# Two-layer vision transformer with a routed sixteen-expert feed-forward layer

A Trainium2 kernel in raw Bass, and a series of changes to it. Each change is traced through the code, then its result is given.

The kernel runs 32 images of 38 tokens through patch embedding, two attention layers with a tanh feed-forward step between them, and a sixteen-expert layer, with explicit semaphores between the engines. A common `tasks` list drives the PE, ScalarE and VectorE; matmul results pass through PSUM buffers such as the two halves `G` of `bank3`, counted by `g_full` and `g_free`. Normalised tiles, those of the expert layer apart, travel through the ring `xn` of `XNB` = 4 slots, and attention values through the three slots of `Vb`. Tokens are scattered by expert into `xbuf`, and the expert loops on PE, ScalarE, VectorE and Pool alternate between two buffers b, ordered by `hid_full`, `hid_act`, `hid_dve`, `y_full`, `y_ready` and `y_stored`. Pool gathers the expert rows back, and VectorE adds them to `h` for the store.

## The inputs

The reference program's inputs, by name, type and shape:

~~~text
x: float32 [32, 3, 96, 96]
cls_tok: float32 [1, 1, 256]
L0_tok_cls_token: float32 [1, 1, 256]
L0_tok_cls_pos_embedding: float32 [1, 1, 256]
L0_tok_ln1_g: float32 [768]
L0_tok_ln1_b: float32 [768]
L0_tok_W: float32 [768, 256]
L0_tok_bias: float32 [256]
L0_tok_ln2_g: float32 [256]
L0_tok_ln2_b: float32 [256]
L0_attn_w_attn: float32 [768, 256]
L0_attn_w_proj: float32 [256, 256]
L0_ffn_weight: float32 [256, 256]
L0_ffn_aux_weight1: float32 [256, 256]
L0_ffn_aux_weight2: float32 [256, 256]
L0_ffn_bias: float32 [256]
L1_attn_Wq: float32 [256, 256]
L1_attn_bq: float32 [256]
L1_attn_Wk: float32 [256, 256]
L1_attn_bk: float32 [256]
L1_attn_Wv: float32 [256, 256]
L1_attn_bv: float32 [256]
L1_attn_Wo: float32 [256, 256]
L1_attn_bo: float32 [256]
L1_attn_head_mask: float32 [16]
L1_ffn_Wg: float32 [256, 16]
L1_ffn_bg: float32 [16]
L1_ffn_W1: float32 [16, 256, 1024]
L1_ffn_b1: float32 [16, 1024]
L1_ffn_W2: float32 [16, 1024, 256]
L1_ffn_b2: float32 [16, 256]
~~~

## The kernel

This version passes the check below. Parts that the changes do not touch are left out, as marked.

~~~python
from contextlib import ExitStack
import numpy as np
import concourse.bass as bass
from concourse import mybir
F32 = mybir.dt.float32
BF16 = mybir.dt.bfloat16
U32 = mybir.dt.uint32
ALU = mybir.AluOpType
ACT = mybir.ActivationFunctionType
AX = mybir.AxisListType
NIMG, CH, IMG, PATCH, DIM = 32, 3, 96, 16, 256
HP = IMG // PATCH
SEQ = HP * HP + 2
NTOK = NIMG * SEQ
HEADS, HD = 16, 16
KC = DIM // 128
PC = CH * PATCH * PATCH // 128
TILE_IMGS = 3
TROWS = TILE_IMGS * SEQ
TILES = -(-NIMG // TILE_IMGS)
GROUP_IMGS = 6
GCOLS = GROUP_IMGS * SEQ
GROUPS = -(-NIMG // GROUP_IMGS)
PAIRS = NIMG // 2
PCOLS = 2 * SEQ
BROW = 64
PROWS = BROW + SEQ
HSTART = [0, 3, 6, 9, 12, 13]
VW = HD + 1
EXP, HID = 16, 1024
HC = HID // 128
CAP = -(-NTOK // EXP)
ECOLS = 96
XNB = 4
SLOTS = 4
EPS = 1e-5
MAGIC = 12582912.0
NEG = -1.0e30
DROP = 65536.0
WEIGHTS = ["L0_ffn_weight", "L0_ffn_aux_weight1", "L1_attn_Wq", "L1_attn_Wk", "L1_attn_Wv", "L1_attn_Wo"]
INS = ["x", "cls_tok", "L0_tok_cls_token", "L0_tok_cls_pos_embedding", "L0_tok_ln1_g", "L0_tok_ln1_b",
# ... lines 42 to 45 left out
def constants():
# ... lines 47 to 64 left out
    pos = np.tile(one, (TILE_IMGS, 1)).astype(np.float32)
    s = np.arange(TROWS) % SEQ
    kinds = np.stack([s >= 2, s == 0, s == 1], 1).astype(np.float32)
    return {"k_ident": np.eye(128, dtype=np.float32), "k_head": head, "k_block": block,
            "k_causal": causal.reshape(128, 8 * SEQ), "k_upto": upto, "k_iota": iota, "k_pos": pos, "k_kinds": kinds}
def rows(t):
    return min(TROWS, NTOK - t * TROWS)
def cols(t):
    return slice(t * TROWS, t * TROWS + rows(t))
def gcols(g):
    return slice(g * GCOLS, min((g + 1) * GCOLS, NTOK))
def bc(ap, axis, n):
    v = ap.unsqueeze(axis)
    shape = list(v.shape)
    shape[axis] = n
    return v.to_broadcast(shape)
def order():
    at = []
    last = lambda t: min((TILE_IMGS * t + TILE_IMGS - 1) // 2, PAIRS - 1)
# ... lines 84 to 106 left out
def tower(nc, i, k, out):
# ... lines 108 to 126 left out
    xbuf = nc.dram_tensor("expert_in", [NTOK, DIM], F32, kind="Internal").ap()
    ybuf = nc.dram_tensor("expert_out", [NTOK, DIM], F32, kind="Internal").ap()
    with ExitStack() as ctx:
        def sb(name, shape, dt=F32):
            return ctx.enter_context(nc.sbuf_tensor(name, shape, dt))
        def sem(name):
            return ctx.enter_context(nc.semaphore(name))
        def carve(arena, sizes):
            at, found = 0, []
            for s in sizes:
                found.append(arena[:, at:at + s])
                at += s
            return found
        XW = CH * PATCH * IMG
# ... lines 141 to 152 left out
        P = P_.rearrange("p (b h n) -> p b h n", b=2, h=HEADS)
# ... lines 154 to 234 left out
        bank = [ctx.enter_context(nc.psum_tensor(f"bank{b}", [128, 1024], F32)) for b in range(4)]
# ... lines 236 to 239 left out
        G = [bank[3][:, 0:512], bank[3][:, 512:1024]]
# ... lines 241 to 264 left out
        dve_done, act_done, pool_done = sem("dve_done"), sem("act_done"), sem("pool_done")
        def chain(eng, s):
            count = [0]
            def link(ins):
                count[0] += 1
                ins.then_inc(s, 1)
                eng.wait_ge(s, count[0])
            return link
        def x_uses():
            return [("x", u, kc, w3) for u in range(2) for kc in range(PC) for w3 in range(2)]
        start = [("T", "qkv0"), ("T", "qkv1"), ("T", "qkv2"), ("T", "proj"), ("T", WEIGHTS[1]), ("T", WEIGHTS[0]),
# ... lines 276 to 289 left out
        xnv = [v[0:96, :].rearrange("p (w n) -> p w n", w=HP) for v in (xn0, x0)]
        def empty_ring(eng, op, link, u):
            n = start_at[u]
            b = n % 6
# ... lines 294 to 307 left out
            ins.then_inc(ring_free[b], 1)
        def g_use(n):
            return n % 2, n // 2
        def emptied(eng, n):
            b, g = g_use(n)
            eng.wait_ge(g_free[b], g + 1)
        block = ctx.enter_context(nc.Block())
        @block.sync
        def _(sp):
            sp.dma_start(ident[:, :], k["k_ident"]).then_inc(l_ident, 16)
            def images(u):
                for c in range(CH):
                    sp.dma_start(xs[u][0:96, c * PATCH * IMG:(c + 1) * PATCH * IMG],
                                 i["x"][16 * u:16 * u + 16, c].rearrange("b (y r) w -> b y (r w)", y=HP)).then_inc(l_x[u][c], 16)
            images(0)
            sp.dma_start(attn_nat, i["L0_attn_w_attn"].rearrange("(o p) n -> p o n", p=128)).then_inc(l_nat[0], 16)
            sp.dma_start(proj_nat, i["L0_attn_w_proj"].rearrange("(o p) n -> p o n", p=128)).then_inc(l_nat[0], 16)
            sp.dma_start(b1n[:, :], i["L1_ffn_b1"].rearrange("e (c p) -> (e c) p", p=128)).then_inc(l_nat[0], 16)
            sp.dma_start(causf, k["k_causal"]).then_inc(l_nat[0], 16)
            images(1)
            for j, names in ((1, ["L0_ffn_weight", "L0_ffn_aux_weight1", "L0_ffn_aux_weight2"]), (2, WEIGHTS[2:4]), (3, WEIGHTS[4:6])):
                for w in names:
                    sp.dma_start(a2 if w == "L0_ffn_aux_weight2" else nat[w], i[w].rearrange("(o p) n -> p o n", p=128)).then_inc(l_nat[j], 16)
            sp.wait_ge(zeroed, 1)
            sp.dma_start(xbuf[0:10 * TROWS, :].rearrange("(t p) n -> p t n", p=TROWS), xnd[:, 0:10, :]).then_inc(l_zero, 16)
            sp.dma_start(xbuf[10 * TROWS:NTOK, :], xnd[0:rows(10), 10, :]).then_inc(l_zero, 16)
            emptied(sp, uses[("tok", 0, TILES - 1)])
            sp.wait_ge(start_done, 2)
            for s in range(SLOTS):
                sp.dma_start(w1s[s], i["L1_ffn_W1"][s].rearrange("(k p) n -> p k n", p=128)).then_inc(w1_here[s], 16)
                sp.dma_start(w2s[s], i["L1_ffn_W2"][s].rearrange("(c p) n -> p c n", p=128)).then_inc(w2_here[s], 16)
            with sp.Fori(1, EXP // SLOTS) as it:
                for s in range(SLOTS):
                    sp.wait_ge(w1_used[s], it)
                    sp.dma_start(w1s[s], i["L1_ffn_W1"][bass.ds(it * SLOTS + s, 1)].rearrange("e (k p) n -> p (e k) n", p=128)).then_inc(w1_here[s], 16)
                    sp.wait_ge(y_full[s % 2], it * (SLOTS // 2) + s // 2 - 1)
                    sp.dma_start(w2s[s], i["L1_ffn_W2"][bass.ds(it * SLOTS + s, 1)].rearrange("e (c p) n -> p (e c) n", p=128)).then_inc(w2_here[s], 16)
            out_rows = out.rearrange("b s n -> (b s) n")
            for t in range(TILES):
                sp.wait_ge(final_ready, t + 1)
                sp.dma_start(out_rows[cols(t), :], h[0:rows(t), t, :]).then_inc(stored, 16)
            sp.wait_ge(stored, 16 * TILES)
        @block.gpsimd
        def _(pool):
            link = chain(pool, pool_done)
            eng = nc.gpsimd
# ... lines 354 to 370 left out
            pool.dma_start(gateW[:, :, :], i["L1_ffn_Wg"].rearrange("(k p) n -> p k n", p=128)).then_inc(l_bias, 16)
            eng.memset(xnd[:, :, :], 0.0).then_inc(zeroed, 1)
            eng.memset(oh[:, :, :], 0.0)
            eng.memset(idf[:, :], 0.0)
            eng.memset(se[:, :], 1.0)
            link(eng.memset(xT.rearrange("p k (b s) -> p k b s", s=SEQ)[:, :, :, 0:2], 0.0))
            for u in range(2):
# ... lines 378 to 382 left out
                if u == 0:
                    pool.wait_ge(l_tok, 48)
                    eng.tensor_tensor(tokWg, tokW, bc(g1[:, :, :], 3, DIM), ALU.mult).then_inc(tokw_ready, 1)
            pool.wait_ge(l_bias, 16 * 20)
            link(eng.tensor_tensor(clsB[:, 1, :], clsB[:, 1, :], clsB[:, 2, :], ALU.add))
# ... lines 388 to 427 left out
            for t in range(TILES):
                eng.indirect_dma_start(out=xbuf, out_offset=bass.IndirectOffsetOnAxis(ap=sloti[0:rows(t), t:t + 1], axis=0),
                                       in_=xnd[0:rows(t), t, :], in_offset=None, bounds_check=NTOK - 1, oob_is_err=False).then_inc(scattered, 16)
            eng.memset(xeT[:, :, :, CAP:ECOLS], 0.0).then_inc(pad_zero, 1)
            pool.wait_ge(scattered, 16 * TILES)
# ... lines 433 to 437 left out
            with pool.Fori(0, EXP // 2 - 1) as it:
                for b in range(2):
                    pool.wait_ge(y_ready[b], it + 1)
                    pool.dma_start(ybuf[bass.ds((it * 2 + b) * CAP, CAP), :], ysb[0:CAP, b, :]).then_inc(y_stored[b], 16)
                    pool.dma_start(b2B[0:CAP, b, :], i["L1_ffn_b2"][bass.ds(it * 2 + b + 2, 1), :].rearrange("e n -> (e n)").partition_broadcast(CAP)
                                   ).then_inc(b2_here[b], 16)
            for b in range(2):
                pool.wait_ge(y_ready[b], EXP // 2)
                pool.dma_start(ybuf[(EXP - 2 + b) * CAP:(EXP - 1 + b) * CAP, :], ysb[0:CAP, b, :]).then_inc(y_stored[b], 16)
            for b in range(2):
                pool.wait_ge(y_stored[b], 16 * EXP // 2)
            for t in range(TILES):
                eng.indirect_dma_start(out=xnd[0:rows(t), t, :], out_offset=None, in_=ybuf,
                                       in_offset=bass.IndirectOffsetOnAxis(ap=sloti[0:rows(t), t:t + 1], axis=0),
                                       bounds_check=NTOK - 1, oob_is_err=False).then_inc(gathered[t], 16)
        @block.tensor
        def _(pe):
            mm, tr = nc.tensor.matmul, nc.tensor.transpose
            pe.wait_ge(l_ident, 16)
            for u in start:
# ... lines 458 to 483 left out
                elif u[0] == "bias":
                    pe.wait_ge(l_tok, 48)
                    for j in range(PC):
                        f, c = j % 2, j // 2
                        ins = mm(ring[b][0:TROWS, 0:DIM], be1[:, f, c:c + 1].to_broadcast([128, TROWS]), tokW[:, f, c, :], start=j == 0, stop=j == PC - 1)
                elif u[0] == "x":
                    _, half, kc, w3 = u
# ... lines 491 to 493 left out
                ins.then_inc(ring_full[b], 1)
            def take(n):
                b, m = g_use(n)
                if m:
                    pe.wait_ge(g_free[b], m)
                return G[b], g_full[b]
            done = {"v": 0, "s": 0, "pt": 0, "pv": 0, "ot": 0, "lnt": 0}
            for kind, l, n in tasks:
                done[kind] = done.get(kind, 0) + 1
                m = done[kind]
                if kind == "tok":
                    if n == 0:
                        pe.wait_ge(tokw_ready, 1)
                        for b in range(6):
                            pe.wait_ge(ring_free[b], ring_total[b])
                    ps, full = take(uses[(kind, l, n)])
                    for j in range(PC):
                        mm_ = mm(ps[0:rows(n), 0:DIM], xT[:, j, cols(n)], tokWg[:, j % 2, j // 2, :], start=j == 0, stop=j == PC - 1)
                    mm_.then_inc(full, 1)
                elif kind == "lnt":
                    pe.wait_ge(xn_ready, m)
                    ps, full = take(uses[(kind, l, n)])
                    src = xnd[:, n, :] if l == 3 else xn[:, (m - 1) % XNB, :]
                    for kc in range(KC):
                        ins = tr(ps[:, kc * TROWS:kc * TROWS + rows(n)], src[0:rows(n), kc * 128:kc * 128 + 128], ident[0:rows(n), 0:rows(n)])
                    ins.then_inc(full, 1)
                elif kind == "qk":
                    for t in range(2 * n, min(2 * n + 2, TILES)):
                        emptied(pe, uses[("lnt", 2 * l, t)])
                    if m == 1:
                        pe.wait_ge(quant_ready, 1)
                    w = wqkvT if l else qkvT
                    width = gcols(n).stop - gcols(n).start
                    for j in range(2):
                        ps, full = take(uses[(kind, l, n)] + j)
                        for oc in range(KC):
                            for kc in range(KC):
                                ins = mm(ps[:, oc * width:(oc + 1) * width], w[:, kc, j * DIM + oc * 128:j * DIM + oc * 128 + 128], xnT[:, kc, gcols(n)],
                                         start=kc == 0, stop=kc == KC - 1)
                        ins.then_inc(full, 1)
                elif kind == "v":
                    pe.wait_ge(rep_ready, m)
                    if m > 1:
                        pe.wait_ge(vb_ready, m - 1)
                    w = wqkvT if l else qkvT
                    for a in range(2):
                        for kc in range(KC):
                            ins = mm(Vp[0:TROWS, a * DIM:(a + 1) * DIM], xnT3[:, n % 2, a, kc, :], w[:, kc, 2 * DIM:3 * DIM],
                                     start=kc == 0, stop=kc == KC - 1)
                    ins.then_inc(v_full, 1)
                elif kind == "s":
# ... lines 545 to 549 left out
                    for f in range(2):
                        o = Sp[:, f, 0:8 * SEQ]
                        if l == 0:
                            mm(o[0:PROWS, :], identb[:, :], causb[:, :], start=True, stop=False, skip_group_check=True)
                        at = n * PCOLS
                        mm(o[0:BROW, :], qT[:, f, at:at + BROW], km[:, n % 2, f, :, 0:SEQ], start=l == 1, stop=True, skip_group_check=True)
                        ins = mm(o[BROW:PROWS, :], qT[:, f, at + SEQ:at + PCOLS], km[:, n % 2, f, :, SEQ:PCOLS], start=l == 1, stop=True, skip_group_check=True)
                    ins.then_inc(s_full, 1)
                elif kind == "pt":
                    pe.wait_ge(p_exp, m)
                    if m > 1:
                        pe.wait_ge(pt_ready, m - 1)
                    for j in range(6):
                        ins = tr(PTp[0:TROWS, j // 3, (j % 3) * PROWS:(j % 3 + 1) * PROWS], P[0:PROWS, n % 2, HSTART[j]:HSTART[j] + 3, :], ident[0:PROWS, 0:PROWS])
                    ins.then_inc(pt_full, 1)
                elif kind == "pv":
                    pe.wait_ge(pt_ready, m)
                    pe.wait_ge(vb_ready, m)
                    if m > 1:
                        pe.wait_ge(on_ready, m - 1)
                    for j in range(6):
                        h0 = 3 * j
                        h1 = min(h0 + 3, HEADS)
                        for a, (r0, r1) in enumerate(((0, BROW), (BROW, PROWS))):
                            ins = mm(Op[r0:r1, h0 * VW:h1 * VW], PTs[0:TROWS, n % 2, j, r0:r1], Vb[0:TROWS, (m - 1) % 3, a, h0:h1, :], start=True, stop=True)
                    ins.then_inc(o_full, 1)
                elif kind == "ot":
                    pe.wait_ge(on_ready, m)
                    ps, full = take(uses[(kind, l, n)])
                    for f in range(2):
                        ins = tr(ps[:, f * PROWS:(f + 1) * PROWS], On[0:PROWS, n % 2, f * 128:f * 128 + 128], ident[0:PROWS, 0:PROWS])
                    ins.then_inc(full, 1)
                elif kind == "proj":
                    for p in range(TILE_IMGS * n // 2, min((TILE_IMGS * n + 2) // 2, PAIRS - 1) + 1):
                        emptied(pe, uses[("ot", l, p)])
                    ps, full = take(uses[(kind, l, n)])
                    w = woT if l else projT
                    for kc in range(KC):
                        ins = mm(ps[0:rows(n), 0:DIM], OT[:, kc, cols(n)], w[:, kc, :], start=kc == 0, stop=kc == KC - 1)
                    ins.then_inc(full, 1)
                elif kind in ("ffn", "log"):
                    emptied(pe, uses[("lnt", 1 if kind == "ffn" else 3, n)])
                    ps, full = take(uses[(kind, l, n)])
                    w, width = (ffnW, DIM) if kind == "ffn" else (gateW, EXP)
                    for kc in range(KC):
                        ins = mm(ps[0:rows(n), 0:width], xnT[:, kc, cols(n)], w[:, kc, :], start=kc == 0, stop=kc == KC - 1)
                    ins.then_inc(full, 1)
            pe.wait_ge(oh_ready, TILES)
            ps, full = take(use_count)
            mm(ps[0:TROWS, 0:TILES * EXP], upto[:, :], oh[:, :, :], start=True, stop=False, skip_group_check=True)
            for t in range(TILES - 1):
                ins = mm(ps[0:TROWS, (t + 1) * EXP:TILES * EXP], ones[0:TROWS, 0:TROWS], bc(oh[:, t, :], 1, TILES - 1 - t), start=False, stop=t == TILES - 2,
                         skip_group_check=True)
            ins.then_inc(full, 1)
            for j in range(6):
                es = range(3 * j, min(3 * j + 3, EXP))
                if j == 0:
                    pe.wait_ge(xe_loaded, 64)
                ps, full = take(use_xe[j])
                for e in es:
                    for kc in range(KC):
                        at = ((e - 3 * j) * KC + kc) * CAP
                        ins = tr(ps[:, at:at + CAP], xe[0:CAP, e, kc * 128:kc * 128 + 128], ident[0:CAP, 0:CAP])
                ins.then_inc(full, 1)
            for j in (4, 5):
                emptied(pe, use_xe[j])
            pe.wait_ge(pad_zero, 1)
            with pe.Fori(0, EXP // SLOTS) as it:
                for s in range(SLOTS):
                    b = s % 2
                    pe.wait_ge(w1_here[s], it * 16 + 16)
                    pe.wait_ge(hid_act[b], it * 2 + s // 2)
                    pe.wait_ge(hid_dve[b], it * 2 + s // 2)
                    for c in range(HC):
                        for kc in range(KC):
                            ins = mm(Hp[b][:, c // 4, (c % 4) * ECOLS:(c % 4 + 1) * ECOLS], w1s[s][:, kc, c * 128:c * 128 + 128],
                                     xeT[:, bass.ds(it * SLOTS + s, 1), kc, :].rearrange("p e n -> p (e n)"), start=kc == 0, stop=kc == KC - 1)
                        if c == HC // 2 - 1:
                            ins.then_inc(hid_full[b], 1)
                    ins.then_inc(hid_full[b], 1)
                    pe.wait_ge(w2_here[s], it * 16 + 16)
                    pe.wait_ge(y_ready[b], it * 2 + s // 2)
                    for c in range(HC):
                        if c == 0:
                            pe.wait_ge(hid_act[b], it * 2 + s // 2 + 1)
                        if c == HC // 2:
                            pe.wait_ge(hid_dve[b], it * 2 + s // 2 + 1)
                        ins = mm(Yp[b][0:CAP, 0:DIM], hT[:, b, c, :], w2s[s][:, c, :], start=c == 0, stop=c == HC - 1)
                        if c == 0:
                            ins.then_inc(w1_used[s], 1)
                    ins.then_inc(y_full[b], 1)
        @block.scalar
        def _(act):
            link = chain(act, act_done)
            eng = nc.scalar
            def copy(d, s, scale):
                return eng.activation(d, s, ACT.Copy, scale=scale)
            for u in start:
                if on_act[u]:
                    empty_ring(act, copy, link, u)
            act.wait_ge(ring_free[0], 1)
            eng.copy(nmx[0:1, 1:2], ident[0:1, 0:1]).then_inc(start_done, 1)
            done = {}
            act.wait_ge(tables_ready, 1)
            for kind, l, n in tasks:
                done[kind] = done.get(kind, 0) + 1
                m = done[kind]
                if (kind, l, n) in uses:
                    b, g = g_use(uses[(kind, l, n)])
                if kind == "lnt":
                    act.wait_ge(g_full[b], g + 1)
                    eng.copy(xnT[:, :, cols(n)], G[b][:, 0:2 * TROWS].rearrange("p (k n) -> p k n", k=KC)[:, :, 0:rows(n)]).then_inc(g_free[b], 1)
                elif kind == "qk":
                    width = gcols(n).stop - gcols(n).start
                    for j, d in ((0, qT), (1, kT)):
                        b, g = g_use(uses[(kind, l, n)] + j)
                        act.wait_ge(g_full[b], g + 1)
                        if l == 0:
                            ins = eng.copy(d[:, :, gcols(n)], G[b][:, 0:2 * width].rearrange("p (k n) -> p k n", k=KC))
# ... lines 669 to 672 left out
                elif kind == "s":
                    act.wait_ge(p_ready, m)
                    eng.activation(P[0:PROWS, n % 2], P[0:PROWS, n % 2], ACT.Exp).then_inc(p_exp, 1)
                elif kind == "pt":
                    act.wait_ge(pt_full, m)
                    if m > 2:
                        act.wait_ge(o_full, m - 2)
                    eng.copy(PTs[0:TROWS, n % 2].rearrange("p (f j) n -> p f (j n)", f=2), PTp[0:TROWS, :, 0:3 * PROWS]).then_inc(pt_ready, 1)
                elif kind == "ot":
                    act.wait_ge(g_full[b], g + 1)
                    s = G[b][:, 0:2 * PROWS].rearrange("p (f n) -> p f n", f=2)
                    for a, r0 in ((0, 0), (1, BROW)):
                        ins = eng.copy(OT[:, :, n * PCOLS + a * SEQ:n * PCOLS + (a + 1) * SEQ], s[:, :, r0:r0 + SEQ])
                    ins.then_inc(g_free[b], 1)
                elif kind == "ffn":
                    emptied(act, uses[(kind, l, n)])
                    eng.activation(fv[0:rows(n), n % 2, :], fv[0:rows(n), n % 2, :], ACT.Tanh).then_inc(tanh_ready, 1)
                elif kind == "log":
                    act.wait_ge(neg_ready, n + 1)
                    eng.activation(ex[0:rows(n), :], lg[0:rows(n), n % 2, :], ACT.Exp, bias=nmx[0:rows(n), n % 2:n % 2 + 1],
                                   accum_out=se[0:rows(n), n:n + 1]).then_inc(se_ready, 1)
            for j in range(0, 6, 2):
                b, g = g_use(use_xe[j])
                act.wait_ge(g_full[b], g + 1)
                ne = min(3, EXP - 3 * j)
                eng.copy(xeT[:, 3 * j:3 * j + ne, :, 0:CAP], G[b][:, 0:ne * KC * CAP].rearrange("p (e k n) -> p e k n", k=KC, n=CAP)).then_inc(g_free[b], 1)
            with act.Fori(0, EXP // 2) as it:
                for b in range(2):
                    act.wait_ge(hid_full[b], it * 2 + 1)
                    act.wait_ge(y_full[b], it)
                    for c in range(HC // 2):
                        ins = eng.activation(hT[:, b, c, :], Hp[b][:, 0, c * ECOLS:c * ECOLS + CAP], ACT.Relu, bias=b1T[:, bass.ds((it * 2 + b) * HC + c, 1)])
                    ins.then_inc(hid_act[b], 1)
        @block.vector
        def _(dve):
            link = chain(dve, dve_done)
            eng = nc.vector
            def copy(d, s, scale):
                return eng.tensor_copy(d, s) if scale == 1.0 else eng.tensor_scalar(d, s, scale, None, ALU.mult)
            def patch_stats(u):
                for w in range(HP):
                    for f in range(2):
                        dve.wait_ge(l_x[u][1], 16)
                        if w == 0:
                            dve.wait_ge(l_x[u][0], 16)
                            dve.wait_ge(l_x[u][2], 16)
                        ins = eng.bn_stats(xst[:, u, w, f, :], xv[u][:, 24 * f:24 * f + 24, w, :])
                link(ins)
                for w in range(HP):
                    ins = eng.bn_aggr(xmv[:, u, w, :], xst[:, u, w].rearrange("p f s -> p (f s)"))
                ins.then_inc(xstats, 1)
# ... lines 724 to 727 left out
            eng.tensor_copy(identb[:, :], ident[:, 0:PROWS]).then_inc(causal_ready, 1)
            eng.tensor_reduce(asum[:, 0:1], attn_nat, AX.XY, ALU.add, apply_absolute_value=True)
            eng.tensor_reduce(asum[:, 1:2], proj_nat, AX.XY, ALU.add, apply_absolute_value=True).then_inc(asum_ready, 1)
            patch_stats(1)
            for u in start:
# ... lines 733 to 765 left out
            normed = [0]
            def stats(src, r, j):
                q = normed[0] % 2
                normed[0] += 1
                if normed[0] > 2:
                    dve.wait_ge(mv_ready, normed[0] - 2)
                link(eng.bn_stats(st[0:r, q, :], src))
                eng.bn_aggr(mv[0:r, j, :], st[0:r, q, :]).then_inc(mv_ready, 1)
            done = {}
            for kind, l, n in tasks:
# ... lines 776 to 783 left out
                    dve.wait_ge(g_free[b], g + 1)
                    stats(yv[0:r, n % 2, :], r, n)
                elif kind == "tokn":
                    dve.wait_ge(rs_ready, rs_rank[("tok", 0, n)])
                    link(eng.scalar_tensor_tensor(out=h[0:r, n, :], in0=yv[0:r, n % 2, :], scalar=mv[0:r, n, 0:1], in1=g2B[0:r, :], op0=ALU.subtract, op1=ALU.mult))
                    link(eng.scalar_tensor_tensor(out=h[0:r, n, :], in0=h[0:r, n, :], scalar=rs[0:r, n, :], in1=addA[0:r, :], op0=ALU.mult, op1=ALU.add))
                elif kind == "lns":
                    stats(h[0:r, n, :], r, (l + 1) * TILES + n)
                elif kind == "lnx":
                    dve.wait_ge(rs_ready, rs_rank[("lns", l, n)])
                    if m > XNB:
                        emptied(dve, uses[lnt_tasks[m - 1 - XNB]])
                    if l == 3:
                        dve.wait_ge(l_zero, 32)
                    j = (l + 1) * TILES + n
                    d = xnd[0:r, n, :] if l == 3 else xn[0:r, (m - 1) % XNB, :]
                    eng.tensor_scalar(d, h[0:r, n, :], mv[0:r, j, 0:1], rs[0:r, j, :], ALU.subtract, ALU.mult).then_inc(xn_ready, 1)
                elif kind == "v":
                    dve.wait_ge(v_full, m)
                    if m > 3:
                        dve.wait_ge(o_full, m - 3)
                    else:
                        dve.wait_ge(tables_ready, 1)
                        eng.tensor_copy(Vb[0:TROWS, (m - 1) % 3, :, :, HD:VW], bc(bc(blockm[:, :], 1, 2), 3, 1))
                    eng.tensor_tensor(Vb[0:TROWS, (m - 1) % 3, :, :, 0:HD], Vp[0:TROWS, :].rearrange("p (a h d) -> p a h d", a=2, h=HEADS),
                                      bc(bc(blockm[:, :], 1, 2), 3, HD), ALU.mult).then_inc(vb_ready, 1)
                elif kind == "s":
                    dve.wait_ge(s_full, m)
                    sv = Sp[0:PROWS, :, 0:8 * SEQ].rearrange("p f (h n) -> p f h n", h=8)
                    mxv = mx[:, n % 2, :].rearrange("p (f h) -> p f h", f=2)
                    link(eng.tensor_reduce(mxv, sv, AX.X, ALU.max))
                    if m > 2:
                        dve.wait_ge(pt_full, m - 2)
                    eng.tensor_tensor(P[0:PROWS, n % 2].rearrange("p (f h) n -> p f h n", f=2), sv, bc(mxv, 3, SEQ), ALU.subtract).then_inc(p_ready, 1)
                elif kind == "pv":
                    dve.wait_ge(o_full, m)
                    if m > 2:
                        emptied(dve, uses[("ot",) + divmod(m - 3, PAIRS)])
                    ov = Op[0:PROWS, 0:HEADS * VW].rearrange("p (h d) -> p h d", h=HEADS)
                    link(eng.reciprocal(rec[:, n % 2, :], ov[:, :, HD]))
                    if l == 1:
                        link(eng.tensor_tensor(rec[:, n % 2, :], rec[:, n % 2, :], hmB[:, :], ALU.mult))
                    d = On[0:PROWS, n % 2, :]
                    ins = eng.tensor_tensor(d.rearrange("p (h d) -> p h d", h=HEADS), ov[:, :, 0:HD], bc(rec[:, n % 2, :], 2, HD), ALU.mult)
                    if l == 1:
                        link(ins)
# ... lines 830 to 843 left out
                elif kind == "log":
                    q = n % 2
                    dve.wait_ge(g_full[b], g + 1)
                    if n >= 2:
                        dve.wait_ge(se_ready, n - 1)
                    eng.tensor_tensor(lg[0:r, q, :], G[b][0:r, 0:EXP], bgB[0:r, :], ALU.add).then_inc(g_free[b], 1)
                    dve.wait_ge(g_free[b], g + 1)
                    link(eng.max(top[0:r, q, :], lg[0:r, q, :]))
# ... lines 852 to 856 left out
            dve.wait_ge(g_full[b], g + 1)
            eng.tensor_tensor(ohc[:, :, :], oh[:, :, :], G[b][0:TROWS, 0:TILES * EXP].rearrange("p (t e) -> p t e", e=EXP), ALU.mult).then_inc(g_free[b], 1)
            dve.wait_ge(g_free[b], g + 1)
            link(eng.tensor_reduce(pos[:, :], ohc[:, :, :], AX.X, ALU.add))
            eng.tensor_scalar(slotf[:, :], idf[:, :], float(CAP), -1.0, ALU.mult, ALU.add)
            link(eng.tensor_scalar(keep[:, :], pos[:, :], CAP + 0.5, None, ALU.is_lt))
            link(eng.tensor_tensor(slotf[:, :], slotf[:, :], pos[:, :], ALU.add))
            link(eng.tensor_scalar(pos[:, :], keep[:, :], -DROP, DROP, ALU.mult, ALU.add))
            link(eng.tensor_tensor(slotf[:, :], slotf[:, :], pos[:, :], ALU.add))
            eng.tensor_copy(sloti[:, :], slotf[:, :]).then_inc(slots_ready, 1)
            dve.wait_ge(se_ready, TILES)
            link(eng.reciprocal(gk[:, :], se[:, :]))
            link(eng.tensor_tensor(gk[:, :], gk[:, :], keep[:, :], ALU.mult))
            for j in range(1, 6, 2):
                b, g = g_use(use_xe[j])
                dve.wait_ge(g_full[b], g + 1)
                ne = min(3, EXP - 3 * j)
                eng.tensor_copy(xeT[:, 3 * j:3 * j + ne, :, 0:CAP], G[b][:, 0:ne * KC * CAP].rearrange("p (e k n) -> p e k n", k=KC, n=CAP)).then_inc(g_free[b], 1)
            with dve.Fori(0, EXP // 2) as it:
                for b in range(2):
                    dve.wait_ge(hid_full[b], it * 2 + 2)
                    dve.wait_ge(y_full[b], it)
                    for c in range(HC // 2, HC):
                        ins = eng.tensor_scalar(hT[:, b, c, :], Hp[b][:, 1, (c - 4) * ECOLS:(c - 4) * ECOLS + CAP], b1T[:, bass.ds((it * 2 + b) * HC + c, 1)], 0.0,
                                                ALU.add, ALU.max)
                    ins.then_inc(hid_dve[b], 1)
                    dve.wait_ge(y_full[b], it + 1)
                    dve.wait_ge(b2_here[b], it * 16 + 16)
                    dve.wait_ge(y_stored[b], it * 16)
                    eng.tensor_tensor(ysb[0:CAP, b, :], Yp[b][0:CAP, 0:DIM], b2B[0:CAP, b, :], ALU.add).then_inc(y_ready[b], 1)
            for t in range(TILES):
                r = rows(t)
                dve.wait_ge(gathered[t], 16)
                eng.scalar_tensor_tensor(out=h[0:r, t, :], in0=xnd[0:r, t, :], scalar=gk[0:r, t:t + 1], in1=h[0:r, t, :], op0=ALU.mult, op1=ALU.add).then_inc(final_ready, 1)
def kernel(**inputs):
    import numpy as _np
    import concourse.bacc as _bacc
    from concourse.bass_utils import run_bass_kernel_spmd as _run
    nc = _bacc.Bacc("TRN2", target_bir_lowering=False, num_devices=1)
    arrays, args, tables = {}, {}, {}
    for name in INS:
        arrays[f"in_{name}"] = a = _np.ascontiguousarray(inputs[name])
        args[name] = nc.dram_tensor(f"in_{name}", a.shape, mybir.dt.from_np(a.dtype), kind="ExternalInput").ap()
    for name, a in constants().items():
        arrays[name] = a
        tables[name] = nc.dram_tensor(name, a.shape, mybir.dt.from_np(a.dtype), kind="ExternalInput").ap()
    out = nc.dram_tensor("out", (NIMG, SEQ, DIM), F32, kind="ExternalOutput").ap()
# ... lines 904 to 907 left out
~~~

## The check

Each version is built for the chip and then run in the instruction-level simulator with its race detector on. The run must end, and the outputs must be finite and agree with the reference within bounds. A version can fail by a data race (a PSUM bank conflict among them), a semaphore race, a deadlock, NaN or inf, wrong values, a read of memory that it has not written, or a refusal by the build. The simulator fills memory that was never written with NaN and refuses most reads of bytes that still belong to an earlier tile.

## Change 1, to the kernel above

~~~diff
--- before.py
+++ after.py
@@ -614,12 +614,13 @@
             for j in (4, 5):
                 emptied(pe, use_xe[j])
             pe.wait_ge(pad_zero, 1)
-            with pe.Fori(0, EXP // SLOTS) as it:
+            def experts(it, first=False):
                 for s in range(SLOTS):
                     b = s % 2
                     pe.wait_ge(w1_here[s], it * 16 + 16)
-                    pe.wait_ge(hid_act[b], it * 2 + s // 2)
-                    pe.wait_ge(hid_dve[b], it * 2 + s // 2)
+                    if not first or s >= 2:
+                        pe.wait_ge(hid_act[b], it * 2 + s // 2)
+                        pe.wait_ge(hid_dve[b], it * 2 + s // 2)
                     for c in range(HC):
                         for kc in range(KC):
                             ins = mm(Hp[b][:, c // 4, (c % 4) * ECOLS:(c % 4 + 1) * ECOLS], w1s[s][:, kc, c * 128:c * 128 + 128],
@@ -628,7 +629,8 @@
                             ins.then_inc(hid_full[b], 1)
                     ins.then_inc(hid_full[b], 1)
                     pe.wait_ge(w2_here[s], it * 16 + 16)
-                    pe.wait_ge(y_ready[b], it * 2 + s // 2)
+                    if not first or s >= 2:
+                        pe.wait_ge(y_ready[b], it * 2 + s // 2)
                     for c in range(HC):
                         if c == 0:
                             pe.wait_ge(hid_act[b], it * 2 + s // 2 + 1)
@@ -638,6 +640,9 @@
                         if c == 0:
                             ins.then_inc(w1_used[s], 1)
                     ins.then_inc(y_full[b], 1)
+            experts(0, first=True)
+            with pe.Fori(1, EXP // SLOTS) as it:
+                experts(it)
         @block.scalar
         def _(act):
             link = chain(act, act_done)
@@ -696,13 +701,17 @@
                 act.wait_ge(g_full[b], g + 1)
                 ne = min(3, EXP - 3 * j)
                 eng.copy(xeT[:, 3 * j:3 * j + ne, :, 0:CAP], G[b][:, 0:ne * KC * CAP].rearrange("p (e k n) -> p e k n", k=KC, n=CAP)).then_inc(g_free[b], 1)
-            with act.Fori(0, EXP // 2) as it:
+            def hidden(it, first=False):
                 for b in range(2):
                     act.wait_ge(hid_full[b], it * 2 + 1)
-                    act.wait_ge(y_full[b], it)
+                    if not first:
+                        act.wait_ge(y_full[b], it)
                     for c in range(HC // 2):
                         ins = eng.activation(hT[:, b, c, :], Hp[b][:, 0, c * ECOLS:c * ECOLS + CAP], ACT.Relu, bias=b1T[:, bass.ds((it * 2 + b) * HC + c, 1)])
                     ins.then_inc(hid_act[b], 1)
+            hidden(0, first=True)
+            with act.Fori(1, EXP // 2) as it:
+                hidden(it)
         @block.vector
         def _(dve):
             link = chain(dve, dve_done)
~~~

The first pass of the PE expert loop and of the ScalarE hidden loop is unrolled ahead of each `Fori`, and some waits are left out of that pass. Two things are to be checked: whether every wait omitted on `hid_act`, `hid_dve`, `y_ready` and `y_full` has a target of zero, and whether `experts` and `hidden` together still run each index once with unchanged later targets.

In `experts(0, first=True)` the slots s = 0 and s = 1 have `s // 2` = 0, so `it * 2 + s // 2` is 0 for `hid_act[b]`, `hid_dve[b]` and `y_ready[b]`. The guard `if not first or s >= 2:` drops those waits only; s = 2 and s = 3 keep their target of 1. In `hidden(0, first=True)` the dropped `act.wait_ge(y_full[b], it)` has target 0 for both b. A count is never below 0, so no omitted wait held anything back.

`experts(0, first=True)` takes indices 0 to 3, and `pe.Fori(1, EXP // SLOTS)` runs it = 1, 2, 3 for indices 4 to 15. `hidden(0, first=True)` takes 0 and 1, and `act.Fori(1, EXP // 2)` runs 1 to 7 for 2 to 15. Each index runs once.

Per expert the PE adds 2 to `hid_full[b]`. ScalarE asks for 1, then 3 to 15; VectorE, still looping from 0, asks for 2 to 16. Expert 4 asks for `hid_act[0]` at 2, which ScalarE supplies after experts 0 and 2. All later targets are as they were.

Verdict: it passes the check.

Result: the version passed the check.

## Change 2, to the kernel above

~~~diff
--- before.py
+++ after.py
@@ -513,7 +513,7 @@
                 elif kind == "lnt":
                     pe.wait_ge(xn_ready, m)
                     ps, full = take(uses[(kind, l, n)])
-                    src = xnd[:, n, :] if l == 3 else xn[:, (m - 1) % XNB, :]
+                    src = xnd[:, n, :] if l == 3 else xn[:, (m - 1) % 2, :]
                     for kc in range(KC):
                         ins = tr(ps[:, kc * TROWS:kc * TROWS + rows(n)], src[0:rows(n), kc * 128:kc * 128 + 128], ident[0:rows(n), 0:rows(n)])
                     ins.then_inc(full, 1)
~~~

The PE transposes of kind `lnt` now pick their `xn` slot by `(m - 1) % 2` instead of `(m - 1) % XNB`. Two things are to be checked: whether each `lnt` reads the slot that the `lnx` counted by its `xn_ready` wait wrote, and whether the `emptied` wait in `lnx` still keeps a slot from being overwritten before its transpose has read it.

On VectorE, `lnx` writes `xn[0:r, (m - 1) % XNB, :]` with `XNB` = 4, then adds 1 to `xn_ready`. The PE's `lnt` waits for `xn_ready` to reach m and reads slot `(m - 1) % 2`. For m = 1 and 2 both name slots 0 and 1. For m = 3 the tile was written to slot 2 and the transpose reads slot 0; for m = 4 the slots are 3 and 1. The `l == 3` transposes, which read `xnd`, escape, and so do those with `(m - 1) % XNB` of 0 or 1. The wait proves that tile 3 exists, but the read goes elsewhere.

`lnx` for m = 5 refills slot 0 after `emptied` on `lnt_tasks[0]`, the first transpose. Slot 0 now also has the third transpose as a reader, which that wait does not cover. This may be a second fault, but the first decides alone: slot 0 holds tile 1 or tile 5, never tile 3.

Every such slot has been written, so the numbers are finite. ScalarE copies another tile's tokens into `xnT[:, :, cols(n)]`, the matmuls use them, and the output disagrees with the reference.

Verdict: it gives wrong values.

Result: the version gave wrong values.

~~~text
output 0 (32, 38, 256): relative error 2.390e-01 (under 2e-2 is asked for); farthest at (29, 0, 216): 1.0889660120010376 for -2.487476348876953
~~~

## Change 3, on top of change 1

~~~diff
--- before.py
+++ after.py
@@ -881,18 +881,23 @@
                 dve.wait_ge(g_full[b], g + 1)
                 ne = min(3, EXP - 3 * j)
                 eng.tensor_copy(xeT[:, 3 * j:3 * j + ne, :, 0:CAP], G[b][:, 0:ne * KC * CAP].rearrange("p (e k n) -> p e k n", k=KC, n=CAP)).then_inc(g_free[b], 1)
-            with dve.Fori(0, EXP // 2) as it:
+            def hidden(it, first=False):
                 for b in range(2):
                     dve.wait_ge(hid_full[b], it * 2 + 2)
-                    dve.wait_ge(y_full[b], it)
+                    if not first:
+                        dve.wait_ge(y_full[b], it)
                     for c in range(HC // 2, HC):
                         ins = eng.tensor_scalar(hT[:, b, c, :], Hp[b][:, 1, (c - 4) * ECOLS:(c - 4) * ECOLS + CAP], b1T[:, bass.ds((it * 2 + b) * HC + c, 1)], 0.0,
                                                 ALU.add, ALU.max)
                     ins.then_inc(hid_dve[b], 1)
                     dve.wait_ge(y_full[b], it + 1)
                     dve.wait_ge(b2_here[b], it * 16 + 16)
-                    dve.wait_ge(y_stored[b], it * 16)
+                    if not first:
+                        dve.wait_ge(y_stored[b], it * 16)
                     eng.tensor_tensor(ysb[0:CAP, b, :], Yp[b][0:CAP, 0:DIM], b2B[0:CAP, b, :], ALU.add).then_inc(y_ready[b], 1)
+            hidden(0, first=True)
+            with dve.Fori(1, EXP // 2) as it:
+                hidden(it)
             for t in range(TILES):
                 r = rows(t)
                 dve.wait_ge(gathered[t], 16)
~~~

The first pass of the VectorE expert loop is unrolled ahead of its `Fori`, without its waits on `y_full` and `y_stored`. Two things are to be checked: whether the first writes of `hT` and `ysb` in `hidden` need no ordering from those two waits, and whether the `Fori` from 1 continues the counts on `hid_full`, `y_full`, `b2_here` and `y_stored` where the unrolled pass stops.

With it = 0 the two dropped waits are `y_full[b]` at 0 and `y_stored[b]` at 0, which are true of any count. The first `hT[:, b, c, :]` stores for c = 4 to 7 still follow `hid_full[b]` at 2, and the PE reads those columns only after `hid_dve[b]` reaches 1. The first `ysb[0:CAP, b, :]` store still follows `y_full[b]` at 1 and `b2_here[b]` at 16, and Pool's store of it waits for `y_ready[b]` at 1. Neither first write took any ordering from the waits removed.

`dve.Fori(1, EXP // 2)` runs it = 1 to 7. On `hid_full[b]` the unrolled pass asks for 2 and the loop for 4 to 16; the PE adds 2 for each of eight experts per b. On `y_full[b]` the targets after the `hT` stores are 1, then 2 to 8, and those before them are 1 to 7. On `b2_here[b]` they are 16, then 32 to 128. `y_stored[b]` starts at 16 in the first looped trip, which is Pool's first store from that buffer. `y_ready[b]` receives 1 + 7 = 8 increments, the number Pool finally waits for.

Verdict: it passes the check.

Result: the version passed the check.

## Change 4, to the kernel above

~~~diff
--- before.py
+++ after.py
@@ -804,8 +804,8 @@
                         dve.wait_ge(o_full, m - 3)
                     else:
                         dve.wait_ge(tables_ready, 1)
-                        eng.tensor_copy(Vb[0:TROWS, (m - 1) % 3, :, :, HD:VW], bc(bc(blockm[:, :], 1, 2), 3, 1))
-                    eng.tensor_tensor(Vb[0:TROWS, (m - 1) % 3, :, :, 0:HD], Vp[0:TROWS, :].rearrange("p (a h d) -> p a h d", a=2, h=HEADS),
+                        eng.tensor_copy(Vb[0:TROWS, n % 3, :, :, HD:VW], bc(bc(blockm[:, :], 1, 2), 3, 1))
+                    eng.tensor_tensor(Vb[0:TROWS, n % 3, :, :, 0:HD], Vp[0:TROWS, :].rearrange("p (a h d) -> p a h d", a=2, h=HEADS),
                                       bc(bc(blockm[:, :], 1, 2), 3, HD), ALU.mult).then_inc(vb_ready, 1)
                 elif kind == "s":
                     dve.wait_ge(s_full, m)
~~~

VectorE now picks the `Vb` slot it writes by `n % 3` instead of `(m - 1) % 3`, for the values and for the `HD:VW` columns. Two things are to be checked: whether the slot written for each pair is the one the PE's `pv` matmuls read in both layers, and whether the `o_full` wait for `m - 3` covers the last reader of the slot being overwritten.

The PE's `pv` waits for `vb_ready` at m and reads `Vb[0:TROWS, (m - 1) % 3, a, h0:h1, :]`, so the m-th `v` must fill that slot. VectorE's `divmod(m - 3, PAIRS)` in `pv` gives the numbering: m = 1 to 16 are pairs 0 to 15 of layer 0, and 17 to 32 are those of layer 1. In layer 0, m - 1 = n and the slots agree. In layer 1, m - 1 = n + 16 and 16 % 3 = 1, so pair n is written to n % 3 and read from (n + 1) % 3. At m = 17 the values go to slot 0 while the matmuls read slot 1, which holds pair 13 of layer 0 or pair 1 of layer 1, never pair 0. The `HD:VW` columns are filled at m = 1, 2, 3 into slots 0, 1, 2 and agree.

The store at m = 17 waits for `o_full` at 14, but slot 0 is read by `pv` 16, since 15 % 3 = 0. This second fault touches pair 15 of layer 0. With the slot mismatch, all sixteen pairs of layer 1 weight finite values of another pair, and the output is wrong.

Verdict: it gives wrong values.

Result: the version gave wrong values.

~~~text
output 0 (32, 38, 256): relative error 2.220e-01 (under 2e-2 is asked for); farthest at (31, 0, 178): -0.5971531867980957 for 3.1197643280029297
~~~

## Change 5, to the kernel above

~~~diff
--- before.py
+++ after.py
@@ -796,7 +796,7 @@
                     if l == 3:
                         dve.wait_ge(l_zero, 32)
                     j = (l + 1) * TILES + n
-                    d = xnd[0:r, n, :] if l == 3 else xn[0:r, (m - 1) % XNB, :]
+                    d = xnd[0:r, n, :] if l == 3 else xn[0:r, (m - 1) % 2, :]
                     eng.tensor_scalar(d, h[0:r, n, :], mv[0:r, j, 0:1], rs[0:r, j, :], ALU.subtract, ALU.mult).then_inc(xn_ready, 1)
                 elif kind == "v":
                     dve.wait_ge(v_full, m)
~~~

The VectorE `lnx` step now writes its `xn` slot by `(m - 1) % 2` instead of `(m - 1) % XNB`. Two things are to be checked: whether the `emptied` wait on `lnt_tasks[m - 1 - XNB]` covers the last transpose that reads the slot being overwritten, and whether the PE's `lnt` reads the same slot that `lnx` wrote for the same `m`.

`lnx` now fills slot `(m - 1) % 2`, so it writes slots 0 and 1 alone. Its guard `if m > XNB:` still starts at m = 5 and waits on `lnt_tasks[m - 1 - XNB]`, the transpose four places back. Slot 0 is refilled at m = 3, two places back, with no `emptied` wait. That guard therefore does not cover the first transpose's read of slot 0, a possible fault that would leave finite numbers of the wrong tile.

The PE reads `xn[:, (m - 1) % XNB, :]`. For m = 3 it waits for `xn_ready` at 3, which is met, and reads slot 2. The `l == 3` norm is a tile's fourth, so m = 3 is a ring read. `lnx` has put its third tile into slot 0, and slot 2 has had nothing from it, nor from any other line printed.

The simulator's fill of unwritten memory is NaN. The two transposes, kc = 0 and 1, carry that into 128 partitions and 2 * 114 = 228 columns of `G[b]`, a half of `bank3`, for ScalarE's copy into `xnT`. The overwrite gives finite data, and at m = 3 it is ordered behind the first transpose's read: VectorE has by then waited on `g_full` for the third `tok`, whose matmuls follow that transpose on the PE; so the NaN shows first. A chip would transpose leftover bytes and be wrong too.

Verdict: it produces NaN or inf.

Result: the version produced NaN or inf.

~~~text
NonfiniteError: bank3 has 29184 nan elements, 100%
~~~
